# Conditioned two-layer GRU, top-two mixture of experts, and quantised feed-forward

A Trainium2 kernel in raw Bass, and a series of changes to it. Each change is traced through the code, then its result is given.

The kernel runs a software pipeline of slots, 16 per chunk, in which PE, ACT, DVE and Pool each work through their own program and meet only at semaphores. In most slots PE adds the recurrent products of two GRU layers, the second five steps behind the first, and the mixture-of-experts work of earlier chunks fills the remaining time at two slots per expert. The GRU and expert products use float16 high and low parts, accumulated in PSUM. Before and during chunks 0 and 1 a side path of `cond_step` calls builds one conditioned output matrix per batch in `layer`, and it borrows the banks `p_gate` and `p_up` before expert 0 needs them. PE counts that path's progress in `c_pe`, DVE in `c_dve` and Pool in `c_pool`.

## The inputs

The reference program's inputs, by name, type and shape:

~~~text
x: float32 [8, 128, 128]
cond_1024: float32 [8, 128]
L0_cond_W_in: float32 [128, 128]
L0_cond_b_in: float32 [128]
L0_cond_Wih0: float32 [384, 128]
L0_cond_Whh0: float32 [384, 128]
L0_cond_bih0: float32 [384]
L0_cond_bhh0: float32 [384]
L0_cond_Wih1: float32 [384, 128]
L0_cond_Whh1: float32 [384, 128]
L0_cond_bih1: float32 [384]
L0_cond_bhh1: float32 [384]
L0_cond_W_out: float32 [128, 128]
L0_cond_b_out: float32 [128]
L0_cond_W_gate: float32 [128, 128]
L0_cond_b_gate: float32 [128]
L0_ffn_W_router: float32 [8, 128]
L0_ffn_W_gate: float32 [8, 512, 128]
L0_ffn_W_up: float32 [8, 512, 128]
L0_ffn_W_down: float32 [8, 128, 512]
L1_cond_base_layer: float32 [128, 128]
L1_cond_w1: float32 [128, 128]
L1_cond_b1: float32 [128]
L1_cond_w2: float32 [128, 2048]
L1_cond_b2: float32 [2048]
L1_cond_ln_g: float32 [128]
L1_cond_ln_b: float32 [128]
L1_ffn_w1: float32 [512, 128]
L1_ffn_b1: float32 [512]
L1_ffn_w2: float32 [128, 512]
L1_ffn_b2: float32 [128]
~~~

## The kernel

This version passes the check below. Parts that the changes do not touch are left out, as marked.

~~~python
from contextlib import ExitStack
import concourse.bass as bass
from concourse import mybir
ALU = mybir.AluOpType
ACT = mybir.ActivationFunctionType
F32 = mybir.dt.float32
F16 = mybir.dt.float16
BF16 = mybir.dt.bfloat16
AX_X = mybir.AxisListType.X
B = 8
T = 128
D = 128
E = 8
F = 512
FB = F // D
R = 8
STEPS = 16
TOK = STEPS * B
CHUNKS = T // STEPS
N = T * B
LAG = 5
GROUP = 4
SPAN = 2 * GROUP
SLOTS = T + LAG
START = 6
PIECE = 512
PIECES = 2 * F // PIECE
DOWN_SPLIT = (20, 21, 23, 25, 27, 29, 30, 31)
DRAIN_FROM = (CHUNKS - 1) * E - 1
W_SCALE = 2.0 ** 12
H_SCALE = 2.0 ** 14
GRU_UNSCALE = 1.0 / (W_SCALE * H_SCALE)
EW_SCALE = 2.0 ** 10
O_SCALE = 2.0 ** 8
MOE_UNSCALE = 1.0 / (EW_SCALE * O_SCALE)
DW_SCALE = 2.0 ** 5
ROUND = 1.5 * 2.0 ** 23
EPS = 1e-5
MIN_RANGE = 1e-6
QP = 127.0
assert LAG == GROUP + 1
PAD = (SPAN + 1) * B
V_BIN, V_BGATE, V_BOUT, V_LNG, V_LNB, V_CB1, V_B1, V_CB2 = 0, 1, 2, 3, 4, 5, 6, 10
VECS = 26
R_, Z_, N_ = 0, 1, 2
IH, HH = 0, 1
def wait_count(eng, semaphore, count):
    if not isinstance(count, int) or count > 0:
        eng.wait_ge(semaphore, count)
def expert_of(c, s):
    k = (s - START) % 16
    return (c - 1 if s >= START else c - 2), k // 2, k % 2
def experts_before(c, s, n):
    chunk, e, _ = expert_of(c, s)
    return (chunk, e - n) if e >= n else (chunk - 1, e - n + E)
def in_drain(chunk, e):
    return isinstance(chunk, int) and chunk * E + e >= DRAIN_FROM
def is_chunk(c):
    return not isinstance(c, int) or 0 <= c < CHUNKS
def has_l1(c, s):
    return not isinstance(c, int) or 0 <= c * STEPS + s - LAG < T
def active(c, s):
    return 0 if is_chunk(c) else 1, 2 if has_l1(c, s) else 1
def has_step(c, s):
    return is_chunk(c) or has_l1(c, s)
def place(s):
    return (s - 1) // SPAN % 2, (s - 1) % SPAN
def by_gate(weights):
    return weights[:, :, :].rearrange("p k (g d) -> p k g d", g=3)
def misc_before(c):
    return CHUNKS + (3 * c - 4 if c > 1 else 0) if isinstance(c, int) else c * 3 + (CHUNKS + 2 - 6)
def down_of(c, s):
    k = c * STEPS + s
    return (DOWN_SPLIT.index(k),) if k in DOWN_SPLIT else ()
def pieces_of(c, s):
    k = c * STEPS + s - 4
    return (k,) if 0 <= k < E * PIECES else ()
COND_PE = {-1: (0, 1), **{s: (s - 1,) for s in range(3, 8)}, 8: (7, 8), 9: (9, 10), 10: (11, 12),
           11: (13, 14), 12: (15, 16), 13: (17,), 15: (18,), 18: (19,), 19: (20,), 20: (21,), 21: (22,)}
COND_DVE = {-1: (0, 1, 2), 14: (3,), 16: (4,), 20: (5,), 21: (6,), 22: (7, 8)}
COND_POOL = 17
GELU_TILES = [(f, slice(0, 2)) for f in range(FB - 1)] + [(FB - 1, slice(0, 1)), (FB - 1, slice(1, 2))]
QUANT_DVE = {5: 0, 7: 1, 11: 2, 13: 3, 15: 4, 17: 5, 19: 6}
QUANT_POOL = 9
QUARTERS = (0, 1, 2, 3)
def build(nc, xT, x_tok, first, gru0, gru1, proj, gate_up, down, cond_rows, biases, cond_w2, ffn, out):
    with ExitStack() as ctx:
        def sb(name, shape, dt=F32):
            return ctx.enter_context(nc.sbuf_tensor(name, shape, dt))
        def sem(name):
            return ctx.enter_context(nc.semaphore(name))
        first_sb = sb("first_sb", [D, 2 * D + B + VECS])
        w_in = first_sb[:, 0:D]
        condT = first_sb[:, D:D + B]
        c_w1 = first_sb[:, D + B + VECS:]
        def vec(k, n=1):
            return first_sb[:, D + B + k:D + B + k + n]
        xT_sb = sb("xT_sb", [D, N])
        x1_tok = sb("x1_tok", [D, CHUNKS, D])
        gru_f = [sb(f"gru_f{i}", [D, 2, 3 * D]) for i in range(2)]
        proj_sb = sb("proj_sb", [D, 3 * D + E])
        w_gate, w_out, base = (proj_sb[:, k * D:(k + 1) * D] for k in range(3))
        w_router = proj_sb[:, 3 * D:3 * D + E]
        gu_f = sb("gu_f", [D, E, 2 * F])
        down_f = sb("down_f", [D, E, FB, D])
        cond_sb = sb("cond_sb", [B, D])
        bias_raw = sb("bias_raw", [D, 2, 3 * D])
        c_w2 = sb("c_w2", [D, 2 * R, D])
        ffn_sb = sb("ffn_sb", [D, 2 * F + D])
        ffn_b2 = ffn_sb[:, 2 * F:2 * F + D]
        ones_f = sb("ones_f", [1, D])
        ident = sb("ident", [D, D])
        batch_mask = sb("batch_mask", [B * R, B])
        expert_no = sb("expert_no", [D, E])
        expert_no_i = sb("expert_no_i", [D, E], mybir.dt.int32)
        pow_half = sb("pow_half", [B, 1])
        warm = sb("warm", [D, 1])
        gru_hi = [sb(f"gru_hi{i}", [D, 2, 3 * D], F16) for i in range(2)]
        gru_lo = [sb(f"gru_lo{i}", [D, 2, 3 * D], F16) for i in range(2)]
        bias_f = sb("bias_f", [D, 4 * D])
        bias_hi = sb("bias_hi", [D, 4 * D], F16)
        bias_parts = sb("bias_parts", [D, 4 * D], F16)
        bias_on = sb("bias_on", [D, 2, SPAN * B], F16)
        mix = sb("mix", [D, 2, TOK])
        mix_hi = sb("mix_hi", [D, N + PAD], F16)
        mix_lo = sb("mix_lo", [D, N + PAD], F16)
        factors = sb("factors", [D, 2, 2, 24])
        addends = sb("addends", [D, 2, 24])
        z_gate = sb("z_gate", [D, 2, B])
        state = sb("state", [D, 2, 2, 24])
        parts = sb("parts", [D, 2 * GROUP, 2, 24], F16)
        gated = sb("gated", [D, STEPS, B])
        cond_gate = sb("cond_gate", [D, B])
        gain = sb("gain", [D, B])
        gu_hi = sb("gu_hi", [D, E, 2 * F], F16)
        gu_lo = sb("gu_lo", [D, E, 2 * F], F16)
        oT = sb("oT", [D, TOK])
        o_hi = sb("o_hi", [D, N], F16)
        o_lo = sb("o_lo", [D, N], F16)
        logits = sb("logits", [D, E])
        top8 = sb("top8", [D, 8])
        top8_at = sb("top8_at", [D, 8], mybir.dt.uint32)
        top8_no = sb("top8_no", [D, 8])
        top_gap = sb("top_gap", [D, 1])
        top_w = sb("top_w", [D, 2])
        share = sb("share", [D, 2, E])
        shares = sb("shares", [D, E])
        sig = sb("sig", [D, 2, F])
        gate_c = sb("gate_c", [D, 2, F])
        silu = sb("silu", [D, 2, F])
        hidden = sb("hidden", [D, 2, F])
        hidden_hi = sb("hidden_hi", [D, 2, F], F16)
# ... lines 153 to 191 left out
        p_rz = ctx.enter_context(nc.psum_tensor("p_rz", [D, 2, 512], F32))
        p_n = ctx.enter_context(nc.psum_tensor("p_n", [D, 2, 512], F32))
        rz_at = p_rz[:, :, 0:32 * SPAN].rearrange("p k (t g l b) -> p k t g l b", g=2, l=2, b=B)
        n_at = p_n[:, :, 0:48 * SPAN].rearrange("p k (t l b a) -> p k t l b a", l=2, b=B, a=3)
        PRE = 48 * SPAN
        p_gu = ctx.enter_context(nc.psum_tensor("p_gu", [D, 2, 512], F32))
        p_ym = ctx.enter_context(nc.psum_tensor("p_ym", [D, 2, 512], F32))
# ... lines 199 to 253 left out
        x1_kept = sem("x1_kept")
        c_dve = sem("c_dve")
        c_pe = sem("c_pe")
        c_act = sem("c_act")
        c_pool = sem("c_pool")
# ... lines 259 to 308 left out
                sp.wait_ge(out_ready, k + 1)
                sp.dma_start(out[:, at, :], o_sb[:, at, :]).then_inc(out_stored, 16)
            sp.wait_ge(out_stored, 16 * len(QUARTERS))
        @block.tensor
        def _(pe):
            def prefill(layer_no, s, slots, moving_hi, moving_lo, first):
                bank_no, at = place(s)
                hi, lo, on = gru_hi[layer_no], gru_lo[layer_no], bias_on[:, layer_no, 0:slots * B]
                for g in (R_, Z_, N_):
                    if g == N_:
                        dst = n_at[:, bank_no, at:at + slots, layer_no, :, 2]
                    else:
                        dst = rz_at[:, bank_no, at:at + slots, g, layer_no, :]
                    pe.matmul(dst, bias_parts[:, g * D:(g + 1) * D], on,
                              start=first and g in (R_, N_), stop=False, skip_group_check=True)
                    w = slice(g * D, (g + 1) * D)
                    pe.matmul(dst, hi[:, IH, w], moving_hi, start=False, stop=False, skip_group_check=True)
                    pe.matmul(dst, lo[:, IH, w], moving_hi, start=False, stop=False, skip_group_check=True)
                    pe.matmul(dst, hi[:, IH, w], moving_lo, start=False, stop=False, skip_group_check=True)
                pe.matmul(n_at[:, bank_no, at:at + slots, layer_no, :, 0], bias_parts[:, 3 * D:4 * D],
                          on, start=False, stop=False, skip_group_check=True)
            def input0(c, s, slots):
                at = bass.ds(c * TOK + s * B, slots * B)
                prefill(0, s, slots, mix_hi[:, at], mix_lo[:, at], True)
            def input1(c, s):
                k = c * STEPS + s
                if isinstance(c, int) and k == LAG:
                    pe.wait_ge(split_lo, 2)
                if place(s)[1]:
                    pe.wait_ge(z_ready, k)
                    pe.wait_ge(cand_ready, k)
                ring = (s - LAG) % (2 * GROUP)
                h = parts[:, ring:ring + GROUP, 0, :]
                prefill(1, s, GROUP, h[:, :, 2:24:3], h[:, :, 1:24:3], False)
            def step(c, s):
                k, ring = c * STEPS + s, (s - 1) % (2 * GROUP)
                bank_no, at = place(s)
                layers = range(*active(c, s))
                wait_count(pe, hi_ready, k)
                for i in layers:
                    h_hi = parts[:, ring, i, 2:24:3]
                    for g in (R_, Z_):
                        for w in (gru_hi[i], gru_lo[i]):
                            pe.matmul(rz_at[:, bank_no, at, g, i, :], w[:, HH, g * D:(g + 1) * D], h_hi,
                                      start=False, stop=False, skip_group_check=True)
                    pe.matmul(n_at[:, bank_no, at, i, :, 0], gru_lo[i][:, HH, 2 * D:3 * D], h_hi,
                              start=False, stop=False, skip_group_check=True)
                wait_count(pe, lo_ready, k)
                for i in layers:
                    for g in (R_, Z_):
                        last = pe.matmul(rz_at[:, bank_no, at, g, i, :],
                                         gru_hi[i][:, HH, g * D:(g + 1) * D], parts[:, ring, i, 1:24:3],
                                         start=False, stop=False, skip_group_check=True)
                last.then_inc(rz_ready, 1)
                for i in layers:
                    both = parts[:, ring, i, :].rearrange("p (b k) -> p b k", k=3)[:, :, 1:3]
                    last = pe.matmul(n_at[:, bank_no, at, i, :, 0:2], gru_hi[i][:, HH, 2 * D:3 * D], both,
                                     start=False, stop=False, skip_group_check=True)
                last.then_inc(nsum_ready, 1)
            def mixed(k):
                wait_count(pe, misc_taken, k - 1)
                dst = mix_banks[k % 2][:, 0:TOK]
                pe.matmul(dst, w_in, xT_sb[:, k * TOK:(k + 1) * TOK], start=True, stop=False)
                pe.matmul(dst.rearrange("p (t b) -> p t b", b=B), ident[:, :],
                          condT.rearrange("p (a b) -> p a b", a=1).to_broadcast([D, STEPS, B]),
                          start=False, stop=True).then_inc(misc_written, 1)
            def expert_products(which, c, s):
                chunk, e, _ = expert_of(c, s)
                if not is_chunk(chunk):
                    return
                bank_, ready = (p_gate, gate_ready) if which == 0 else (p_up, up_ready)
                j = chunk * E + e
                if isinstance(chunk, int) and chunk == 0 and e == 0:
                    pe.wait_ge(c_dve, 14 + 2 * which)
                x_hi, x_lo = o_hi[:, bass.ds(chunk * TOK, TOK)], o_lo[:, bass.ds(chunk * TOK, TOK)]
                if which == 0:
                    if e == 0:
                        pe.wait_ge(o_lo_ready, chunk + 1)
                    if isinstance(chunk, int) and chunk == 0:
                        pe.wait_ge(gu_lo_ready, PIECES * (e + 1))
                    wait_count(pe, gate_read, j)
                else:
                    wait_count(pe, hidden_ready, j)
                for f, product in ((n // 3, n % 3) for n in range(3 * FB)):
                    w = slice(which * F + f * D, which * F + (f + 1) * D)
                    last = pe.matmul(bank_[:, f * D:(f + 1) * D], (gu_hi, gu_lo, gu_hi)[product][:, e, w],
                                     (x_hi, x_hi, x_lo)[product], start=product == 0, stop=product == 2)
                last.then_inc(ready, 1)
            def down_proj(c, s, before, blocks):
                chunk, e = experts_before(c, s, before)
                if is_chunk(chunk):
                    j = chunk * E + e
                    if blocks[0] == 0:
                        wait_count(pe, acc_ready, j)
                        pe.wait_ge(hidden_hi_ready, j + 1)
                        if in_drain(chunk, e):
                            pe.wait_ge(hidden_lo_dve, j - DRAIN_FROM + 1)
                        else:
                            pe.wait_ge(hidden_lo_pool, j + 1)
                        if isinstance(chunk, int) and chunk == 0:
                            pe.wait_ge(down_lo_ready, e + 1)
                    for f in blocks:
                        at = slice(f * D, (f + 1) * D)
                        pe.matmul(p_y[:, 0:D], hidden_hi[:, e % 2, at], down_hi[:, e, f, :],
                                  start=f == 0, stop=False)
                        pe.matmul(p_y[:, 0:D], hidden_hi[:, e % 2, at], down_lo[:, e, f, :],
                                  start=False, stop=False)
                        last = pe.matmul(p_y[:, 0:D], hidden_lo[:, e % 2, at], down_hi[:, e, f, :],
                                         start=False, stop=f == FB - 1)
                    if blocks[-1] == FB - 1:
                        last.then_inc(y_ready, 1)
            def cond_step(n):
                if n == 0:
                    pe.wait_ge(c_dve, 7)
                    pe.transpose(p_gate[:, 0:B], ln_x[:, :], ident[0:B, 0:B]).then_inc(c_pe, 1)
                elif n == 1:
                    pe.wait_ge(c_dve, 8)
                    pe.matmul(p_gate[:, 0:B], c_w1, ae[:, :], start=True, stop=True).then_inc(c_pe, 1)
                elif n < 18:
                    k = n - 2
                    if k == 0:
                        pe.wait_ge(c_act, 1)
                        pe.wait_ge(got["c_w2"], 16)
                    at = (k // R) * B * R + k % R
                    pe.matmul(p_gate[:, at:at + B * R - R + 1:R], c_w2[:, k, :], ch[:, :],
                              start=True, stop=True).then_inc(c_pe, 1)
                elif n == 18:
                    pe.wait_ge(c_dve, 10)
                    for k in range(2):
                        last = pe.transpose(p_y[0:B * R, k * D:(k + 1) * D],
                                            ab[:, k, :, :].rearrange("p b r -> p (b r)"), ident[:, :])
                    last.then_inc(c_pe, 1)
                else:
                    quarter = n - 19
                    pe.wait_ge(c_pool, 2)
                    for b in (2 * quarter, 2 * quarter + 1):
                        last = pe.matmul((p_gate, p_up)[b // 4][:, b % 4 * D:(b % 4 + 1) * D], ab_T[:, 0:D],
                                         b_T[:, b, :], start=True, stop=True)
                    last.then_inc(c_pe, 1)
            def slot(c, s):
                if has_step(c, s):
                    step(c, s)
                if isinstance(c, int) and c == 0 and s == 0:
                    input0(0, 1, SPAN)
                if is_chunk(c) and s % SPAN == SPAN - 2:
                    if isinstance(c, int) and s == SPAN - 2:
                        pe.wait_ge(mix_ready, 2 if c == 0 else CHUNKS)
                    input0(c, s + 3, SPAN)
                if isinstance(c, int) and c == 0:
                    if s == 1:
                        pe.wait_ge(got["x"], 16)
# ... lines 460 to 483 left out
                if has_l1(c, s + 1) and (s + 1) % GROUP == LAG % GROUP:
                    input1(c, s + 1)
                if isinstance(c, int) and c < 2:
                    for n in COND_PE.get(c * STEPS + s, ()):
                        cond_step(n)
# ... lines 489 to 510 left out
            pe.wait_ge(misc_taken, misc_before(CHUNKS + 1) + 1)
            pe.wait_ge(c_dve, 16)
            for b in range(B):
                last = pe.matmul((p_gate, p_up)[b // 4][:, b % 4 * T:(b % 4 + 1) * T], layer[:, b, :],
# ... lines 515 to 517 left out
            def all_max(k):
                pe.wait_ge(part_max_ready, k + 1)
                pe.transpose(p_y[0:1, 0:D], part_top[:, k:k + 1], ident[:, :]).then_inc(max_turned, 1)
                pe.wait_ge(row_max_ready, k + 1)
                pe.matmul(p_y[:, 256:257], ones_f[:, :], row_top[:, k:k + 1], start=True, stop=True)\
                    .then_inc(max_spread, 1)
# ... lines 524 to 545 left out
        def _(act):
# ... lines 547 to 559 left out
            def mixed(k):
                act.wait_ge(misc_written, k + 1)
                wait_count(act, mix_ready, k - 1)
                act.activation(mix[:, k % 2, :], mix_banks[k % 2][:, 0:TOK], ACT.Tanh, bias=vec(V_BIN))\
                    .then_inc(misc_taken, 1)
                act.wait_ge(misc_taken, k + 1)
                act.activation(mix_hi[:, k * TOK:(k + 1) * TOK], mix[:, k % 2, :], ACT.Copy,
                               scale=H_SCALE).then_inc(mix_hi_ready, 1)
            def split_weights(layer_no):
                for gates, sign in ((slice(0, 3, 2), 1.0), (slice(1, 2), -1.0)):
                    last = act.activation(by_gate(gru_hi[layer_no])[:, :, gates, :],
                                          by_gate(gru_f[layer_no])[:, :, gates, :], ACT.Copy,
                                          scale=sign * W_SCALE)
                last.then_inc(split_hi, 1)
            def split_expert(piece):
                e, q = piece // PIECES, piece % PIECES
                at = slice(q * PIECE, (q + 1) * PIECE)
                if q == 0:
                    act.wait_ge(got_gu[e], 16)
                act.activation(gu_hi[:, e, at], gu_f[:, e, at], ACT.Copy,
                               scale=EW_SCALE).then_inc(gu_hi_ready, 1)
            def split_down(e):
                if e == 0:
                    act.wait_ge(got["down"], 16)
                act.activation(down_hi[:, e, :, :], down_f[:, e, :, :], ACT.Copy, scale=DW_SCALE)\
                    .then_inc(down_hi_ready, 1)
            def out_of_gate(c, s):
                chunk, e, part = expert_of(c, s)
                if is_chunk(chunk):
                    j = chunk * E + e
                    if part == 0:
                        act.wait_ge(gate_ready, j + 1)
                        wait_count(act, silu_ready, j - 1)
                        act.activation(sig[:, e % 2, :], p_gate[:, :], ACT.Sigmoid, scale=MOE_UNSCALE)
                    else:
                        act.activation(gate_c[:, e % 2, :], p_gate[:, :], ACT.Copy, scale=MOE_UNSCALE)\
                            .then_inc(gate_read, 1)
            def high_of_hidden(c, s):
                chunk, e = experts_before(c, s, 2)
                if is_chunk(chunk):
                    j = chunk * E + e
                    act.wait_ge(hidden_ready, j + 1)
                    wait_count(act, y_ready, j - 1)
                    act.activation(hidden_hi[:, e % 2, :], hidden[:, e % 2, :], ACT.Copy)\
                        .then_inc(hidden_hi_ready, 1)
            def slot(c, s):
                if has_step(c, s):
                    gru(c, s)
                if s == LAG and is_chunk(c - 1):
                    act.wait_ge(o_projected, c)
                    if not (isinstance(c, int) and c == 1):
                        act.wait_ge(logits_ready, c - 1)
                        act.wait_ge(o_lo_ready, c - 1)
# ... lines 613 to 624 left out
                if s == START + 6 and is_chunk(c - 2):
                    act.wait_ge(x1_transposed, c - 1)
                    act.activation(x1T[:, bass.ds((c - 2) * TOK, TOK)], p_misc[:, 0:TOK], ACT.Copy)\
                        .then_inc(misc_taken, 1)
                if isinstance(c, int) and c < 2:
                    if c == 0 and 2 <= s <= CHUNKS:
                        mixed(s - 1)
# ... lines 632 to 647 left out
            mixed(0)
            act.wait_ge(c_pe, 2)
            act.activation(ch[:, :], p_gate[:, 0:B], ACT.Gelu, bias=vec(V_CB1)).then_inc(c_act, 1)
            act.activation(warm[:, :], warm[:, :], ACT.Sigmoid)
# ... lines 652 to 681 left out
        def _(dve):
# ... lines 683 to 685 left out
                def flat(x):
                    return x[:, l0:l1, :].rearrange("p l k -> p (l k)")
# ... lines 688 to 707 left out
            def mixed_lo(k):
                dve.wait_ge(mix_hi_ready, k + 1)
                cols = slice(k * TOK, (k + 1) * TOK)
                dve.scalar_tensor_tensor(out=mix_lo[:, cols], in0=mix[:, k % 2, :], scalar=H_SCALE,
                                         in1=mix_hi[:, cols], op0=ALU.mult, op1=ALU.subtract)\
                    .then_inc(mix_ready, 1)
            def split_weights(layer_no):
                dve.wait_ge(split_hi, layer_no + 1)
                for kind in (IH, HH):
                    for gates, sign in ((slice(0, 3, 2), 1.0), (slice(1, 2), -1.0)):
                        last = dve.scalar_tensor_tensor(
                            out=by_gate(gru_lo[layer_no])[:, kind, gates, :],
                            in0=by_gate(gru_f[layer_no])[:, kind, gates, :], scalar=sign * W_SCALE,
                            in1=by_gate(gru_hi[layer_no])[:, kind, gates, :],
                            op0=ALU.mult, op1=ALU.subtract)
                last.then_inc(split_lo, 1)
            def split_expert(piece):
                e, q = piece // PIECES, piece % PIECES
                at = slice(q * PIECE, (q + 1) * PIECE)
                dve.wait_ge(gu_hi_ready, piece + 1)
                dve.scalar_tensor_tensor(out=gu_lo[:, e, at], in0=gu_f[:, e, at], scalar=EW_SCALE,
                                         in1=gu_hi[:, e, at], op0=ALU.mult, op1=ALU.subtract)\
                    .then_inc(gu_lo_ready, 1)
            def split_down(e):
                dve.wait_ge(down_hi_ready, e + 1)
                dve.scalar_tensor_tensor(out=down_lo[:, e, :, :], in0=down_f[:, e, :, :], scalar=DW_SCALE,
                                         in1=down_hi[:, e, :, :], op0=ALU.mult, op1=ALU.subtract)\
                    .then_inc(down_lo_ready, 1)
# ... lines 736 to 748 left out
            def low_of_hidden(c, s):
                chunk, e = experts_before(c, s, 2)
                if is_chunk(chunk) and in_drain(chunk, e):
                    j = chunk * E + e
                    dve.wait_ge(hidden_hi_ready, j + 1)
                    dve.tensor_tensor(hidden_lo[:, e % 2, :], hidden[:, e % 2, :], hidden_hi[:, e % 2, :],
                                      ALU.subtract).then_inc(hidden_lo_dve, 1)
            def add_expert(c, s):
                chunk, e = experts_before(c, s, 3)
                if is_chunk(chunk):
                    j = chunk * E + e
                    dve.wait_ge(y_ready, j + 1)
                    if e == 0:
                        dve.wait_ge(router_step, 7 * (chunk + 1))
                        if isinstance(chunk, int) and chunk == 0:
                            dve.wait_ge(got["x_tok"], 16)
                        old = x1_tok[:, bass.ds(chunk, 1), :].rearrange("p a d -> p (a d)")
                    else:
                        dve.wait_ge(acc_ready, j)
                        old = acc[:, 1 - e % 2, :]
                    if e == 1 and not (isinstance(chunk, int) and chunk == 0):
                        dve.wait_ge(x1_transposed, chunk)
                        dve.wait_ge(x1_kept, chunk)
# ... lines 772 to 781 left out
                    dve.max(top8[:, :], logits[:, :]).then_inc(router_step, 1)
                    dve.wait_ge(router_step, n + 1)
                    dve.tensor_tensor(top_gap[:, :], top8[:, 1:2], top8[:, 0:1], ALU.subtract)\
                        .then_inc(gap_ready, 1)
                elif part == 2:
                    dve.max_index(top8_at[:, :], top8[:, :], logits[:, :]).then_inc(router_step, 1)
                    dve.wait_ge(router_step, n + 2)
                    dve.tensor_copy(top8_no[:, :], top8_at[:, :]).then_inc(router_step, 1)
                elif part == 5:
                    dve.wait_ge(router_step, n + 3)
                    dve.wait_ge(top_w_ready, c)
                    for k in range(2):
                        dve.tensor_scalar(share[:, k, :], expert_no[:, :], top8_no[:, k:k + 1], top_w[:, k:k + 1],
                                          ALU.is_equal, ALU.mult).then_inc(router_step, 1)
                    dve.wait_ge(router_step, n + 5)
                    dve.tensor_tensor(shares[:, :], share[:, 0, :], share[:, 1, :], ALU.add)\
                        .then_inc(router_step, 2)
            def split_biases():
                dve.wait_ge(got["bias"], 32)
                b, raw = bias_f, bias_raw
                dve.tensor_tensor(b[:, 0:2 * D], raw[:, IH, 0:2 * D], raw[:, HH, 0:2 * D], ALU.add)\
                    .then_inc(bias_step, 1)
                dve.tensor_scalar(b[:, 2 * D:4 * D].rearrange("p (k d) -> p k d", k=2), raw[:, :, 2 * D:3 * D],
                                  W_SCALE, None, ALU.mult)
                dve.wait_ge(bias_step, 1)
                dve.tensor_scalar(b[:, 0:D], b[:, 0:D], W_SCALE, None, ALU.mult)
                dve.tensor_scalar(b[:, D:2 * D], b[:, D:2 * D], -W_SCALE, None, ALU.mult).then_inc(bias_step, 1)
                dve.wait_ge(bias_step, 2)
                dve.tensor_copy(bias_hi[:, :], b[:, :]).then_inc(bias_step, 1)
                dve.wait_ge(bias_step, 3)
                dve.tensor_copy(bias_parts[0:D // 2, :], bias_hi[0:D // 2, :]).then_inc(bias_step, 1)
                dve.tensor_tensor(bias_parts[D // 2:D, :], b[D // 2:D, :], bias_hi[D // 2:D, :],
                                  ALU.subtract).then_inc(bias_step, 1)
            def cond_step(n):
                if n == 0:
                    dve.wait_ge(got["cond"], 16)
                    dve.tensor_reduce(ln_sum[:, :], cond_sb[:, :], AX_X, ALU.add).then_inc(c_dve, 1)
                    dve.wait_ge(c_dve, 1)
                    dve.tensor_scalar(ln_sum[:, :], ln_sum[:, :], 1.0 / D, None, ALU.mult).then_inc(c_dve, 1)
                    dve.wait_ge(c_dve, 2)
                    dve.tensor_scalar(ln_x[:, :], cond_sb[:, :], ln_sum[:, 0:1], None, ALU.subtract)\
                        .then_inc(c_dve, 1)
                    dve.wait_ge(c_dve, 3)
                    dve.tensor_tensor(ln_sq[:, :], ln_x[:, :], ln_x[:, :], ALU.mult).then_inc(c_dve, 1)
                    dve.wait_ge(c_dve, 4)
                    dve.tensor_reduce(ln_var[:, :], ln_sq[:, :], AX_X, ALU.add).then_inc(c_dve, 1)
                    dve.wait_ge(c_dve, 5)
                    dve.tensor_scalar(ln_var[:, :], ln_var[:, :], 1.0 / D, EPS, ALU.mult, ALU.add)\
                        .then_inc(c_dve, 1)
                elif n == 1:
                    dve.wait_ge(c_pool, 1)
                    dve.tensor_scalar(ln_x[:, :], ln_x[:, :], ln_rstd[:, 0:1], None, ALU.mult)\
                        .then_inc(c_dve, 1)
                elif n == 2:
                    dve.wait_ge(c_pe, 1)
                    dve.wait_ge(got["first"], 16)
                    dve.tensor_scalar(ae[:, :], p_gate[:, 0:B], vec(V_LNG), vec(V_LNB), ALU.mult, ALU.add)\
                        .then_inc(c_dve, 1)
                elif n == 3:
                    dve.wait_ge(c_pe, 18)
                    for k in range(2):
                        dve.tensor_tensor(ab[:, k, :, :],
                                          p_gate[:, k * B * R:(k + 1) * B * R].rearrange("p (b r) -> p b r", r=R),
                                          vec(V_CB2 + k * R, R).rearrange("p (a r) -> p a r", a=1)
                                          .to_broadcast([D, B, R]), ALU.add).then_inc(c_dve, 1)
                    dve.wait_ge(got["proj"], 16)
                    dve.tensor_tensor(base_id[:, :], base, ident[:, :], ALU.add).then_inc(c_dve, 1)
                elif n == 4:
                    dve.wait_ge(c_pe, 19)
                    dve.tensor_copy(ab_T[:, :], p_y[0:B * R, 0:2 * D]).then_inc(c_dve, 1)
                else:
                    half, quarter = (n - 5) // 2, (n - 5) % 2
                    dve.wait_ge(c_pe, 21 + 2 * half)
                    if n == 5:
                        dve.wait_ge(c_dve, 11)
                    at = 4 * half + 2 * quarter
                    dve.tensor_tensor(layer[:, at:at + 2, :],
                                      (p_gate, p_up)[half][:, quarter * 2 * D:(quarter + 1) * 2 * D]
                                      .rearrange("p (b o) -> p b o", b=2),
                                      base_id[:, :].rearrange("p (a o) -> p a o", a=1).to_broadcast([D, 2, D]),
                                      ALU.add).then_inc(c_dve, 1)
            def quant_weights(n):
                if n < 2:
                    dve.wait_ge(got["ffn"], 16)
                    dve.tensor_reduce(w_max[:, n:n + 1], ffn_sb[:, n * F:(n + 1) * F], AX_X, ALU.max,
                                      apply_absolute_value=True).then_inc(wq_dve, 1)
                elif n == 2:
                    dve.wait_ge(wq_pool, 1)
                    dve.tensor_scalar(w_step[:, :], w_amax[:, :], MIN_RANGE, 1.0 / QP, ALU.max, ALU.mult)\
                        .then_inc(wq_dve, 1)
                    dve.wait_ge(wq_dve, 3)
                    dve.reciprocal(w_inv[:, :], w_step[:, :]).then_inc(wq_dve, 1)
                    dve.wait_ge(wq_dve, 4)
                elif n < 5:
                    k = n - 3
                    dve.tensor_scalar(w_round[:, k, :], ffn_sb[:, k * F:(k + 1) * F], w_inv[:, k:k + 1], ROUND,
                                      ALU.mult, ALU.add).then_inc(wq_dve, 1)
                else:
                    k = n - 5
                    dve.wait_ge(wq_dve, 5 + k)
                    dve.tensor_scalar(w_q[:, k, :], w_round[:, k, :], -ROUND, None, ALU.add).then_inc(wq_dve, 1)
            def slot(c, s):
                def between():
                    if s in (START, START + 2) and is_chunk(c - 1):
                        router(c, s - START)
                if has_step(c, s):
                    gru(c, s, between)
                else:
                    between()
                if s == LAG and is_chunk(c - 1):
                    dve.wait_ge(o_hi_ready, c)
                    at = bass.ds((c - 1) * TOK, TOK)
                    dve.scalar_tensor_tensor(out=o_lo[:, at], in0=oT[:, :], scalar=O_SCALE, in1=o_hi[:, at],
                                             op0=ALU.mult, op1=ALU.subtract).then_inc(o_lo_ready, 1)
                if expert_of(c, s)[2] == 1:
                    low_of_hidden(c, s)
                    add_expert(c, s)
                if s in (START + 1, START + 5) and is_chunk(c - 1):
                    router(c, s - START)
                if expert_of(c, s)[2] == 0:
                    gate_times_up(c, s)
                if isinstance(c, int) and c < 2:
                    if c == 0:
                        if 3 <= s <= CHUNKS + 1:
                            mixed_lo(s - 2)
                        if s == 2:
                            split_weights(1)
                        if s == 4:
                            dve.wait_ge(gain_ready, 1)
                            dve.tensor_scalar(gain[:, :], cond_gate[:, :], 1.0, 1.0 / H_SCALE, ALU.add, ALU.mult)\
                                .then_inc(gain_ready, 1)
                    for piece in pieces_of(c, s):
                        split_expert(piece)
                    for e in down_of(c, s):
                        split_down(e)
                    for n in COND_DVE.get(c * STEPS + s, ()):
                        cond_step(n)
                if isinstance(c, int) and c >= CHUNKS and (c - CHUNKS) * STEPS + s in QUANT_DVE:
                    quant_weights(QUANT_DVE[(c - CHUNKS) * STEPS + s])
            dve.memset(factors[:, :, :, :], 0.0)
            dve.memset(addends[:, :, :], 0.0)
            dve.memset(state[:, 0, 0, :], 0.0)
            dve.memset(state[:, LAG % 2, 1, :], 0.0)
            dve.memset(parts[:, 2 * GROUP - 1, 0, :], 0.0)
            dve.memset(parts[:, LAG - 1, 1, :], 0.0)
# ... lines 927 to 934 left out
            dve.memset(factors[:, 1, :, 1:24:3], H_SCALE).then_inc(init_done, 1)
            for n in COND_DVE[-1]:
                cond_step(n)
            split_weights(0)
# ... lines 939 to 957 left out
            def all_max(k):
                dve.wait_ge(max_turned, k + 1)
                dve.tensor_reduce(row_top[:, k:k + 1], p_y[0:1, 0:D], AX_X, ALU.max).then_inc(row_max_ready, 1)
                dve.wait_ge(max_spread, k + 1)
                dve.tensor_scalar(q_step[:, k:k + 1], p_y[:, 256:257], MIN_RANGE, 1.0 / QP, ALU.max, ALU.mult)\
                    .then_inc(q_step_ready, 1)
                dve.wait_ge(q_step_ready, k + 1)
                dve.reciprocal(q_inv[:, k:k + 1], q_step[:, k:k + 1]).then_inc(step_ready, 1)
                dve.tensor_tensor(out_step[:, k:k + 1], w_step[:, k:k + 1], q_step[:, k:k + 1], ALU.mult)\
                    .then_inc(step_ready, 1)
                dve.wait_ge(step_ready, 2 * k + 2)
# ... lines 969 to 1004 left out
        def _(pool):
            def low_of_hidden(c, s):
                chunk, e = experts_before(c, s, 2)
                if is_chunk(chunk) and expert_of(c, s)[2] == 0 and not in_drain(chunk, e):
                    j = chunk * E + e
                    pool.wait_ge(hidden_hi_ready, j + 1)
                    wait_count(pool, y_ready, j - 1)
                    pool.tensor_tensor(hidden_lo[:, e % 2, :], hidden[:, e % 2, :], hidden_hi[:, e % 2, :],
                                       ALU.subtract).then_inc(hidden_lo_pool, 1)
            def silu_of_gate(c, s):
                chunk, e, part = expert_of(c, s)
                if is_chunk(chunk) and part == 1:
                    j = chunk * E + e
                    pool.wait_ge(gate_read, j + 1)
                    wait_count(pool, hidden_ready, j - 1)
                    pool.tensor_tensor(silu[:, e % 2, :], gate_c[:, e % 2, :], sig[:, e % 2, :], ALU.mult)\
                        .then_inc(silu_ready, 1)
            def slot(c, s):
                if isinstance(c, int) and c * STEPS + s == COND_POOL:
                    pool.wait_ge(c_dve, 12)
                    pool.tensor_tensor(b_T[:, :, :],
                                       ab_T[:, D:2 * D].rearrange("p (a d) -> p a d", a=1)
                                       .to_broadcast([B * R, B, D]),
                                       batch_mask[:, :].rearrange("p (b a) -> p b a", a=1)
                                       .to_broadcast([B * R, B, D]), ALU.mult).then_inc(c_pool, 1)
                if isinstance(c, int) and c == CHUNKS and s == QUANT_POOL:
                    pool.wait_ge(wq_dve, 2)
                    pool.partition_all_reduce(w_amax[:, :], w_max[:, :], D, bass.bass_isa.ReduceOp.absmax)\
                        .then_inc(wq_pool, 1)
                if has_l1(c, s):
                    count = c * STEPS + s - LAG
                    if isinstance(c, int) and count == 0:
                        pool.wait_ge(gain_ready, 2)
                    if s == LAG and not (isinstance(c, int) and c == 0):
                        pool.wait_ge(o_projected, c)
                    pool.wait_ge(state_ready, count + LAG + 1)
# ... lines 1041 to 1064 left out
            pool.tensor_copy(expert_no[:, :], expert_no_i[:, :]).then_inc(iota_ready, 1)
            pool.wait_ge(c_dve, 6)
            pool.tensor_tensor(ln_rstd[:, :], ln_var[:, :], pow_half[:, :], ALU.pow).then_inc(c_pool, 1)
            for s in range(16):
# ... lines 1069 to 1083 left out
def kernel(x, cond_1024, **w):
# ... lines 1085 to 1089 left out
    def col(v):
        return v.reshape(-1, D).T
    x_time = x.transpose(1, 0, 2).reshape(N, D)
    def gru(i):
        return np.stack([c[f"L0_cond_Wih{i}"].T, c[f"L0_cond_Whh{i}"].T], axis=1)
# ... lines 1095 to 1119 left out
    args = [nc.dram_tensor(k, a.shape, mybir.dt.from_np(a.dtype), kind="ExternalInput").ap()
            for k, a in arrays.items()]
    out = nc.dram_tensor("out", (TOK, CHUNKS, D), F32, kind="ExternalOutput").ap()
# ... lines 1123 to 1126 left out
~~~

## The check

Each version is built for the chip and then run in the instruction-level simulator with its race detector on. The run must end, and the outputs must be finite and agree with the reference within bounds. A version can fail by a data race (a PSUM bank conflict among them), a semaphore race, a deadlock, NaN or inf, wrong values, a read of memory that it has not written, or a refusal by the build. The simulator fills memory that was never written with NaN and refuses most reads of bytes that still belong to an earlier tile.

## Change 1, to the kernel above

~~~diff
--- before.py
+++ after.py
@@ -77,7 +77,7 @@
     return (k,) if 0 <= k < E * PIECES else ()
 COND_PE = {-1: (0, 1), **{s: (s - 1,) for s in range(3, 8)}, 8: (7, 8), 9: (9, 10), 10: (11, 12),
            11: (13, 14), 12: (15, 16), 13: (17,), 15: (18,), 18: (19,), 19: (20,), 20: (21,), 21: (22,)}
-COND_DVE = {-1: (0, 1, 2), 14: (3,), 16: (4,), 20: (5,), 21: (6,), 22: (7, 8)}
+COND_DVE = {-1: (0, 1, 2), 14: (3,), 16: (4,), 19: (5,), 20: (6,), 21: (7,), 22: (8,)}
 COND_POOL = 17
 GELU_TILES = [(f, slice(0, 2)) for f in range(FB - 1)] + [(FB - 1, slice(0, 1)), (FB - 1, slice(1, 2))]
 QUANT_DVE = {5: 0, 7: 1, 11: 2, 13: 3, 15: 4, 17: 5, 19: 6}
@@ -378,8 +378,6 @@
                     return
                 bank_, ready = (p_gate, gate_ready) if which == 0 else (p_up, up_ready)
                 j = chunk * E + e
-                if isinstance(chunk, int) and chunk == 0 and e == 0:
-                    pe.wait_ge(c_dve, 14 + 2 * which)
                 x_hi, x_lo = o_hi[:, bass.ds(chunk * TOK, TOK)], o_lo[:, bass.ds(chunk * TOK, TOK)]
                 if which == 0:
                     if e == 0:
@@ -851,7 +849,7 @@
                     dve.tensor_copy(ab_T[:, :], p_y[0:B * R, 0:2 * D]).then_inc(c_dve, 1)
                 else:
                     half, quarter = (n - 5) // 2, (n - 5) % 2
-                    dve.wait_ge(c_pe, 21 + 2 * half)
+                    dve.wait_ge(c_pe, 20 + n - 5)
                     if n == 5:
                         dve.wait_ge(c_dve, 11)
                     at = 4 * half + 2 * quarter
~~~

The change runs DVE's `cond_step` 5 to 8 one per slot from slot 19, has each wait on `c_pe` for its own quarter's count, and removes the `c_dve` wait from `expert_products`. Two things are to be checked: whether DVE never reads `p_gate` or `p_up` while PE writes that bank's other quarter, and whether the remaining waits order those reads before expert 0's products overwrite both banks.

PE's `cond_step(19)`, in slot 18, writes columns 0 to 255 of `p_gate` and brings `c_pe` to 2 + 16 + 1 + 1 = 20. `cond_step(20)`, in slot 19, writes columns 256 to 511. It waits only for `c_pool` 2, which Pool reaches in slot 17, and it alone makes `c_pe` 21. DVE's `cond_step(5)` is now in slot 19 too and asks for 20. PE issues `cond_step(20)` after `step(1, 3)`, so nothing signalled by that step covers it.

DVE can therefore read `p_gate` while PE writes its other half. The 512 fp32 columns are one bank, and the Trainium skill's PSUM page says a TensorE write and a VectorE read collide there even on disjoint columns. `cond_step(7)`, at count 22 in slot 21, meets PE's `cond_step(22)` the same way on `p_up`.

For expert 0, `o_lo_ready` 1 comes in slot 21, behind the last `p_gate` read. The up products add no wait of their own, since `hidden_ready` is asked for j = 0, while `cond_step(8)` reads `p_up` in slot 22. That second fault lies later than slot 19.

Verdict: it fails with a data race.

Result: the version failed with a data race.

~~~text
PsumBankConflict: PSUM bank conflict (core 0): DVE READ(p_gu) and the earlier PE WRITE(p_gu) both use PSUM bank 4, partitions 0-31, and nothing orders them: the earlier instruction is PE instruction #425 and engine DVE is only synchronized with PE instructions through #423. Two engines may not access one 2048-byte PSUM bank within the same 32-partition quadrant at the same time, reads included and whether or not their bytes overlap (here partitions 0-127 on PE and 0-127 on DVE): the bank is one single-ported RAM per partition and the hardware does not arbitrate. On trn2 the NEFF runs to completion and NRT reports TRAINIUM_NC_ERROR_TYPE_PSUM_COLLISION (NRT_EXEC_COMPLETED_WITH_ERR, code 1004), a colliding read can return corrupted data and a colliding Activation or DVE write is mostly dropped; measured for every pairing of a PE write, an Activation read or write and a DVE read or write in one block, clean across quadrants and across banks. Order the two with a semaphore wait, or put them on different banks. (neuron-cc's scheduler fences such pairs, in a pass concourse does not run; Tile serializes the accesses to each PSUM bank.)
[cut]
~~~

## Change 2, to the kernel above

~~~diff
--- before.py
+++ after.py
@@ -77,7 +77,7 @@
     return (k,) if 0 <= k < E * PIECES else ()
 COND_PE = {-1: (0, 1), **{s: (s - 1,) for s in range(3, 8)}, 8: (7, 8), 9: (9, 10), 10: (11, 12),
            11: (13, 14), 12: (15, 16), 13: (17,), 15: (18,), 18: (19,), 19: (20,), 20: (21,), 21: (22,)}
-COND_DVE = {-1: (0, 1, 2), 14: (3,), 16: (4,), 20: (5,), 21: (6,), 22: (7, 8)}
+COND_DVE = {-1: (0, 1, 2), 14: (3,), 16: (4,), 19: (5,), 20: (6,), 21: (7,), 22: (8,)}
 COND_POOL = 17
 GELU_TILES = [(f, slice(0, 2)) for f in range(FB - 1)] + [(FB - 1, slice(0, 1)), (FB - 1, slice(1, 2))]
 QUANT_DVE = {5: 0, 7: 1, 11: 2, 13: 3, 15: 4, 17: 5, 19: 6}
~~~

The change spreads DVE's `cond_step` 5 to 8 over slots 19 to 22, one per slot, and leaves every wait as it is. Two things are to be checked: whether PE can reach `c_pe` counts 21 and 23 without needing anything DVE issues after its waits in slots 19 and 21, and whether the `c_dve` counts in `expert_products` still cover the last reads of `p_gate` and `p_up`.

DVE's `cond_step(5)`, now last in slot 19, waits for `c_pe` 21. PE makes 20 in slot 18 and 21 in slot 19, with `cond_step(20)`. Before that stand `step(1, 3)`, which asks for `hi_ready` and `lo_ready` 19, the steps of slots 0 to 18, and `c_pool` 2, which rests on `c_dve` 12 from slot 16. In slot 21 `cond_step(7)` waits for 23, which PE's `cond_step(22)` makes in that slot after `step(1, 5)`, whose counts of 21 belong to slots 0 to 20, as do the `z_ready` and `cand_ready` 21 that `input1(1, 5)` asks for at the end of slot 20. PE needs nothing that DVE issues behind either wait. At 21 both quarters of `p_gate` are written, at 23 both of `p_up`, because matmuls complete in program order.

`c_dve` stands at 12 after `cond_step(4)`. Steps 5 to 8 keep their order and raise it to 13, 14, 15 and 16 in slots 19 to 22. `pe.wait_ge(c_dve, 14 + 2 * which)` asks for 14 before the gate products, covering both `p_gate` reads, and for 16 before the up products, covering both `p_up` reads. The last read stays in slot 22, as before the change, and its own wait is for `c_pe` 23, made in slot 21, so count 16 still arrives.

Verdict: it passes the check.

Result: the version passed the check.

## Change 3, to the kernel above

~~~diff
--- before.py
+++ after.py
@@ -378,8 +378,6 @@
                     return
                 bank_, ready = (p_gate, gate_ready) if which == 0 else (p_up, up_ready)
                 j = chunk * E + e
-                if isinstance(chunk, int) and chunk == 0 and e == 0:
-                    pe.wait_ge(c_dve, 14 + 2 * which)
                 x_hi, x_lo = o_hi[:, bass.ds(chunk * TOK, TOK)], o_lo[:, bass.ds(chunk * TOK, TOK)]
                 if which == 0:
                     if e == 0:
~~~

The change removes PE's wait on `c_dve` before expert 0's first gate and up products, leaving DVE's `cond_step` schedule as it was. Two things are to be checked: whether another wait orders the `p_gate` read of `cond_step(6)` in slot 21 before the gate products overwrite that bank, and whether another orders the `p_up` reads of `cond_step(7)` and `cond_step(8)` in slot 22 before the up products.

In slot 21 DVE, after `gru`, makes `o_lo_ready` 1, at `s == LAG`, then runs `split_down(1)`, and only then `cond_step(6)`, which reads columns 256 to 511 of `p_gate`. `expert_of(1, 6)` places expert 0's gate products in slot 22. Their remaining waits are `o_lo_ready` 1, `gu_lo_ready` 2, met by slots 4 and 5, and `wait_count(pe, gate_read, j)`, which does nothing for j = 0. `step(1, 6)` asks for counts of 22, the steps of slots 0 to 21, and DVE calls `gru` ahead of `cond_step`.

None of these covers the read. With `o_lo_ready` at 1, PE can write columns 0 to 127 of `p_gate` while DVE still has `cond_step(6)` to finish. It is one bank, and the Trainium skill's PSUM page counts disjoint columns as a collision.

The up products ask for `hidden_ready` 0, which is no wait, and `cond_step(7)` and `cond_step(8)` read `p_up` at the end of slot 22. That second fault comes later, since PE issues the gate products first.

Verdict: it fails with a data race.

Result: the version failed with a data race.

~~~text
PsumBankConflict: PSUM bank conflict (core 0): PE WRITE(p_gu) and the earlier DVE READ(p_gu) both use PSUM bank 4, partitions 0-31, and nothing orders them: the earlier instruction is DVE instruction #186 and engine PE is only synchronized with DVE instructions through #184. Two engines may not access one 2048-byte PSUM bank within the same 32-partition quadrant at the same time, reads included and whether or not their bytes overlap (here partitions 0-127 on DVE and 0-127 on PE): the bank is one single-ported RAM per partition and the hardware does not arbitrate. On trn2 the NEFF runs to completion and NRT reports TRAINIUM_NC_ERROR_TYPE_PSUM_COLLISION (NRT_EXEC_COMPLETED_WITH_ERR, code 1004), a colliding read can return corrupted data and a colliding Activation or DVE write is mostly dropped; measured for every pairing of a PE write, an Activation read or write and a DVE read or write in one block, clean across quadrants and across banks. Order the two with a semaphore wait, or put them on different banks. (neuron-cc's scheduler fences such pairs, in a pass concourse does not run; Tile serializes the accesses to each PSUM bank.)
[cut]
~~~

## Change 4, on top of change 2

~~~diff
--- before.py
+++ after.py
@@ -378,8 +378,6 @@
                     return
                 bank_, ready = (p_gate, gate_ready) if which == 0 else (p_up, up_ready)
                 j = chunk * E + e
-                if isinstance(chunk, int) and chunk == 0 and e == 0:
-                    pe.wait_ge(c_dve, 14 + 2 * which)
                 x_hi, x_lo = o_hi[:, bass.ds(chunk * TOK, TOK)], o_lo[:, bass.ds(chunk * TOK, TOK)]
                 if which == 0:
                     if e == 0:
~~~

With DVE's `cond_step` 5 to 8 already in slots 19 to 22, the change removes PE's `c_dve` wait before expert 0's first gate and up products. Two things are to be checked: whether `o_lo_ready` or another wait orders the last `p_gate` read, in slot 20, before the gate products, and whether any remaining wait orders the `p_up` read of `cond_step(8)`, in slot 22, before the up products.

The last `p_gate` read is `cond_step(6)`, at the end of DVE's slot 20. `o_lo_ready` becomes 1 in slot 21, from a later instruction of the same queue, and the Trainium skill's PSUM page calls VectorE's queue strict FIFO. The gate products of chunk 0 wait for it with `pe.wait_ge(o_lo_ready, chunk + 1)`, so they start after that read.

`cond_step(8)` reads columns 256 to 511 of `p_up` and is the last call in DVE's slot 22. Expert 0 holds slots 22 and 23 by `expert_of`. For the up products `expert_products` takes its `else` branch, `wait_count(pe, hidden_ready, j)`, and with j = 0 that issues no wait. Even `step(1, 7)` in slot 23 asks only for `hi_ready` and `lo_ready` 23, the steps of slots 0 to 22, and DVE calls `gru` before `cond_step` in each slot.

PE can therefore write columns 0 to 127 of `p_up` while DVE reads the other half of the same bank, a collision although the columns differ. PE's later products overwrite the columns being read as well.

Verdict: it fails with a data race.

Result: the version failed with a data race.

~~~text
PsumBankConflict: PSUM bank conflict (core 0): PE WRITE(p_gu) and the earlier DVE READ(p_gu) both use PSUM bank 5, partitions 0-31, and nothing orders them: the earlier instruction is DVE instruction #194 and engine PE is only synchronized with DVE instructions through #193. Two engines may not access one 2048-byte PSUM bank within the same 32-partition quadrant at the same time, reads included and whether or not their bytes overlap (here partitions 0-127 on DVE and 0-127 on PE): the bank is one single-ported RAM per partition and the hardware does not arbitrate. On trn2 the NEFF runs to completion and NRT reports TRAINIUM_NC_ERROR_TYPE_PSUM_COLLISION (NRT_EXEC_COMPLETED_WITH_ERR, code 1004), a colliding read can return corrupted data and a colliding Activation or DVE write is mostly dropped; measured for every pairing of a PE write, an Activation read or write and a DVE read or write in one block, clean across quadrants and across banks. Order the two with a semaphore wait, or put them on different banks. (neuron-cc's scheduler fences such pairs, in a pass concourse does not run; Tile serializes the accesses to each PSUM bank.)
[cut]
~~~
